# A change to a kernel

A Trainium2 kernel in Tile for eight cores. Each change is traced through the code before it is run; then its result is given, and at the end why.

## The inputs

From the reference program:

~~~python
kernel_name = 'mk_adaln_d1_jaxref_r8_7c14a1'
~~~

The reference program's inputs, by name, type and shape, before any split over the cores:

~~~text
L0_attn_x: bfloat16 [8, 512, 128]
L0_attn_A: bfloat16 [64, 64]
L0_attn_Bw: bfloat16 [64, 128]
L0_attn_Bb: bfloat16 [64]
L0_attn_Cw: bfloat16 [128, 64]
L0_attn_Cb: bfloat16 [128]
L0_attn_Dw: bfloat16 [128, 128]
L0_attn_Db: bfloat16 [128]
L0_attn_W_ih: bfloat16 [384, 128]
L0_attn_b_ih: bfloat16 [384]
L0_attn_W_hh: bfloat16 [384, 128]
L0_attn_b_hh: bfloat16 [384]
L0_attn_proj_w: bfloat16 [128, 128]
L0_attn_proj_b: bfloat16 [128]
L0_attn_gate_w: bfloat16 [2, 128]
L0_attn_gate_b: bfloat16 [2]
L0_ffn_gate_w: bfloat16 [8, 128]
L0_ffn_w1: bfloat16 [8, 128, 512]
L0_ffn_b1: bfloat16 [8, 512]
L0_ffn_w2: bfloat16 [8, 512, 128]
L0_ffn_b2: bfloat16 [8, 128]
L0_c: bfloat16 [8, 128]
L0_wmod: bfloat16 [128, 768]
~~~

## The kernel

This version passes the check below.

~~~python
from contextlib import ExitStack
from concourse import mybir
import concourse.bass as bass
from concourse.masks import make_identity
F32 = mybir.dt.float32
BF = mybir.dt.bfloat16
F16 = mybir.dt.float16
I32 = mybir.dt.int32
AF = mybir.ActivationFunctionType
ALU = mybir.AluOpType
AX = mybir.AxisListType
ET = mybir.EngineType
CORES = ("core_a", "core_b", "hbm")
T = 512
D = 128
NG = 13
WU = 64
C = 8
NJ = 32
TOL_G = 2.0 ** -5
TOL_S = 2.0 ** -4
def input_shard_spec():
    return {"L0_attn_x": (CORES, None, None), "L0_c": (CORES, None)}
def kernel(tc, ins, outs):
    nc = tc.nc
    out = outs[0]
    g = lambda n: ins["L0_attn_" + n]
    te, ve, se, gp, sy = nc.tensor, nc.vector, nc.scalar, nc.gpsimd, nc.sync
    with ExitStack() as ctx:
        cp = ctx.enter_context(tc.tile_pool(name="const", bufs=1))
        wk = ctx.enter_context(tc.tile_pool(name="work", bufs=2))
        pp = ctx.enter_context(tc.tile_pool(name="psum", bufs=1, space=bass.MemoryType.PSUM))
        def bank(tag, shape, dt=F32):
            return pp.tile(shape, dt, name=tag, tag=tag)
        def toks(i, off=0):
            lo = off + 256 * (i // 2) + i % 2
            return slice(lo, lo + 255, 2)
        def load(eng, name, shape, src):
            t = cp.tile(shape, BF, name=name)
            dst = t[:].rearrange("p (a b) d -> p a (b d)", b=2) if name == "x" else t[:]
            eng.dma_start(out=dst, in_=src)
            return t
        order = tc.manual_schedule(engines={ET.PE, ET.Activation, ET.DVE, ET.Pool})
        order.__enter__()
        zer = cp.tile([128, 4, 128], F16, name="zer")
        ve.memset(zer[:], 0.0)
        eps = cp.tile([128, 1], F32, name="eps")
        ve.memset(eps[:], 1e-5)
        x = load(sy, "x", [128, 4, D], ins["L0_attn_x"][0].rearrange("(a p b) d -> p a b d", p=128, b=2).rearrange("p a b d -> p a (b d)"))
        wmod = load(gp, "wmod", [128, 768], ins["L0_wmod"][:, :])
        wih = load(se, "wih", [128, 3, D], g("W_ih")[:, :].rearrange("(c p) d -> p c d", p=128))
        ccol = load(sy, "ccol", [128, 1], ins["L0_c"][0].unsqueeze(1))
        se.preload_act_table_set("natural_log_exp_and_others")
        whh = load(se, "whh", [128, 3, D], g("W_hh")[:, :].rearrange("(c p) d -> p c d", p=128))
        bih = load(sy, "bih", [1, 384], g("b_ih")[:].unsqueeze(0))
        bhh = load(sy, "bhh", [1, 384], g("b_hh")[:].unsqueeze(0))
        sBw = load(sy, "sBw", [64, D], g("Bw")[:, :])
        sA = load(sy, "sA", [64, 2, 64], g("A")[:, :].unsqueeze(1).to_broadcast([64, 2, 64]))
        bbr = load(sy, "bbr", [1, 2, 64], g("Bb")[:].unsqueeze(0).unsqueeze(0).to_broadcast([1, 2, 64]))
        idb = cp.tile([128, 128], BF, name="idb")
        make_identity(nc, idb[:])
        sDw = load(sy, "sDw", [128, D], g("Dw")[:, :])
        sPw = load(sy, "sPw", [128, D], g("proj_w")[:, :])
        sCw = load(sy, "sCw", [128, 2, 64], g("Cw")[:, :].unsqueeze(1).to_broadcast([128, 2, 64]))
        sgw = load(sy, "sgw", [2, D], g("gate_w")[:, :])
        cbr = load(sy, "cbr", [1, D], g("Cb")[:].unsqueeze(0))
        dbr = load(sy, "dbr", [1, D], g("Db")[:].unsqueeze(0))
        pbr = load(sy, "pbr", [1, D], g("proj_b")[:].unsqueeze(0))
        gbr = load(sy, "gbr", [1, 2], g("gate_b")[:].unsqueeze(0))
        fgw = load(sy, "fgw", [8, D], ins["L0_ffn_gate_w"][:, :])
        b1r = load(sy, "b1r", [32, D], ins["L0_ffn_b1"][:, :].rearrange("e (c p) -> (e c) p", p=128))
        b2r = load(sy, "b2r", [8, D], ins["L0_ffn_b2"][:, :])
        w2 = load(sy, "w2", [128, 32, D], ins["L0_ffn_w2"][:, :, :].rearrange("e (c p) h -> p (e c) h", p=128))
        w1 = load(sy, "w1", [128, 8, 512], ins["L0_ffn_w1"][:, :, :].rearrange("e h f -> h e f"))
        ones = cp.tile([1, D], BF, name="ones")
        gp.memset(ones[:], 1.0)
        idh = cp.tile([128, 128], F16, name="idh")
        gp.tensor_copy(idh[:], idb[:])
        atb = cp.tile([128, 128], BF, name="atb")
        gp.memset(atb[:], 0.0)
        bxp = cp.tile([128, WU + 256], F16, name="bxp")
        gp.memset(bxp[0:64, 0:WU], 0.0)
        G = [cp.tile([128, T + 2], F16, name=f"G{i}") for i in range(2)]
        for t_ in G:
            gp.memset(t_[:, 0:2], 0.0)
        GL = G[(NG - 1) % 2]
        INJ = cp.tile([128, 4, 4, 128], F16, name="INJ")
        nw = cp.tile([128, 192], F16, name="nw")
        idf = cp.tile([128, 128], F32, name="idf")
        w8 = cp.tile([128, 8], F32, name="w8")
        oneb = cp.tile([128, 1], BF, name="oneb")
        nid = nw[:, 64:192]
        gp.memset(nw[:], 0.0)
        gp.tensor_scalar(nid, idh[:], -1.0, None, ALU.mult)
        gp.tensor_copy(idf[:], idb[:])
        for e in range(8):
            gp.memset(w8[:, e:e + 1], float(8 - e))
        gp.memset(oneb[:], 1.0)
        hT = cp.tile([128, T], F16, name="hT")
        wihT = cp.tile([128, 3, D], BF, name="wihT")
        whhT = cp.tile([128, 3, D], BF, name="whhT")
        bwT = cp.tile([128, 64], BF, name="bwT")
        oW = cp.tile([128, 3, D], F16, name="oW")
        cwT, dwT, pwT = oW[:, 0, :], oW[:, 1, :], oW[:, 2, :]
        gwT = cp.tile([128, 2], BF, name="gwT")
        fb_ = cp.tile([128, 40], F32, name="fb_")
        fgT, b1T = fb_[:, 0:8], fb_[:, 8:40]
        modc = cp.tile([128, 4], F32, name="modc")
        bcol = cp.tile([128, 5], F32, name="bcol")
        gab = cp.tile([128, 2, D], F32, name="gab")
        gaB, gbB = gab[:, 0, :], gab[:, 1, :]
        gx = cp.tile([128, 4, 2], F32, name="gx")
        ybr = cp.tile([1, 2, D], F16, name="ybr")
        w2g = cp.tile([128, 32, D], BF, name="w2g")
        b2g = cp.tile([8, D], F16, name="b2g")
        S = cp.tile([128, 256], F16, name="S")
        Sw = cp.tile([128, NJ], F16, name="Sw")
        Shi = cp.tile([128, 256], BF, name="Shi")
        Slo = cp.tile([128, 256], BF, name="Slo")
        st = cp.tile([128, 4, 6], F32, name="st")
        mv = cp.tile([128, 4, 2], F32, name="mv")
        sd = cp.tile([128, 4], F32, name="sd")
        rs = cp.tile([128, 4], F32, name="rs")
        xn = cp.tile([128, 4, D], F16, name="xn")
        csb = cp.tile([128, 128], F16, name="csb")
        cc_ = cp.tile([128, 3], F32, name="cc_")
        def keep_clock(n):
            warm = bank("X3", [128, 512])
            for _ in range(n):
                te.matmul(warm[:], zer[:, 0, :], zer[:].rearrange("p a b -> p (a b)"), start=True, stop=True)
        keep_clock(8)
        wtp = bank("ZA", [128, 3, D], BF)
        for k in range(3):
            te.transpose(wtp[:, k, :], wih[:, k, :], idb[:])
        for i in range(4):
            ve.bn_stats(st[:, i, :], x[:, i, :])
        ve.tensor_scalar(cc_[:, 0:1], ccol[:], -80.0, None, ALU.max)
        for i in range(4):
            ve.bn_aggr(mv[:, i, :], st[:, i, :])
        se.activation(cc_[:, 1:2], cc_[:, 0:1], AF.Exp, scale=-1.0)
        se.activation(sd[:], mv[:, :, 1], AF.Ln, bias=eps[:])
        ve.tensor_scalar(cc_[:, 1:2], cc_[:, 1:2], 1.0, None, ALU.add)
        ve.reciprocal(cc_[:, 2:3], cc_[:, 1:2])
        ve.tensor_scalar(csb[:], ccol[:].to_broadcast([128, 128]), cc_[:, 2:3], None, ALU.mult)
        se.activation(rs[:], sd[:], AF.Exp, scale=-0.5)
        se.copy(wihT[:], wtp[:])
        se.preload_act_table_set("silu_and_others")
        keep_clock(4)
        mcp = bank("X0", [128, 16])
        xtp = bank("ZB", [128, T], F16)
        for k, j in enumerate((1, 0, 4, 3)):
            te.matmul(mcp[:, k:k + 1], wmod[:, j * D:(j + 1) * D], csb[:, 0:1], start=True, stop=True)
        for i in range(4):
            ve.tensor_scalar(xn[:, i, :], x[:, i, :], mv[:, i, 0:1], rs[:, i:i + 1], ALU.subtract, ALU.mult)
            te.transpose(xtp[:, i * D:(i + 1) * D], xn[:, i, :], idh[:])
        ve.tensor_copy(modc[:], mcp[:, 0:4])
        ve.tensor_scalar(modc[:, 0:4:2], mcp[:, 0:4:2], 1.0, None, ALU.add)
        mcq = bank("X1", [128, 16])
        for k in range(3):
            te.matmul(mcq[:, k:k + 1], bih[:, k * D:(k + 1) * D], ones[:, 0:1], start=True, stop=k == 2)
            if k < 2:
                te.matmul(mcq[:, k:k + 1], bhh[:, k * D:(k + 1) * D], ones[:, 0:1], start=False, stop=True)
        te.matmul(mcq[:, 3:4], bhh[:, 256:384], ones[:, 0:1], start=True, stop=True)
        te.matmul(mcq[:, 4:5], bbr[:].rearrange("o a b -> o (a b)"), ones[:, 0:1], start=True, stop=True)
        stp = bank("s1", [128, 128], BF)
        te.transpose(stp[:, 64:128], sBw[:], idb[0:64, 0:64])
        te.transpose(stp[:, 0:64], sA[:].rearrange("m a k -> m (a k)"), idb[0:64, 0:64])
        ile = lambda ap: ap.rearrange("d (q p) -> d p q", q=2)
        two = lambda ap: ap.rearrange("d (p q) -> d p q", q=2)
        ve.tensor_scalar(two(hT[:, 0:256]), ile(xtp[:, 0:256]), modc[:, 0:1], modc[:, 1:2], ALU.mult, ALU.add)
        se.activation(two(hT[:, 256:512]), ile(xtp[:, 256:512]), AF.Identity, bias=modc[:, 1:2], scale=modc[:, 0:1])
        ve.tensor_copy(bcol[:], mcq[:, 0:5])
        ve.tensor_scalar(bcol[:, 3:4], mcq[:, 3:4], 0.5, None, ALU.mult)
        ve.tensor_copy(bwT[:], stp[:, 64:128])
        def gate_in(h, k, tag):
            ip = bank(tag, [128, 256])
            te.matmul(ip[:], wihT[:, k, :], hT[:, 256 * h:256 * h + 256], start=True, stop=True)
            dst = INJ[:, 2 * h:2 * h + 2, k + 1, :]
            src = ip[:].rearrange("p (s t) -> p s t", s=2)
            if k == 1:
                ve.tensor_scalar(dst, src, bcol[:, k:k + 1], None, ALU.add)
            else:
                se.activation(dst, src, AF.Identity, bias=bcol[:, k:k + 1])
        gate_in(0, 0, "X1")
        gate_in(0, 1, "X2")
        bp = bank("s0", [128, WU + 256])
        te.matmul(bp[0:64, 0:256], bwT[:], hT[:, 0:256], start=True, stop=True)
        te.matmul(bp[64:128, :], bwT[:], hT[:, 256 - WU:512], start=True, stop=True)
        ve.tensor_scalar(bxp[64:128, :], bp[64:128, :], bcol[64:128, 4:5], None, ALU.add)
        se.activation(bxp[0:64, WU:], bp[0:64, 0:256], AF.Identity, bias=bcol[0:64, 4:5])
        gate_in(0, 2, "X3")
        ve.tensor_scalar(INJ[:, :, 0, :], zer[:], bcol[:, 3:4], None, ALU.add)
        ve.tensor_copy(atb[0:64, 0:64], stp[0:64, 0:64])
        ve.tensor_copy(atb[64:128, 64:128], stp[64:128, 0:64])
        wtq = bank("ZA", [128, 3, D], BF)
        for k in range(3):
            te.transpose(wtq[:, k, :], whh[:, k, :], idb[:])
        gate_in(1, 0, "X0")
        gate_in(1, 1, "X1")
        gate_in(1, 2, "X2")
        ve.tensor_copy(whhT[:, 0:2, :], wtq[:, 0:2, :])
        ve.tensor_scalar(whhT[:, 2, :], wtq[:, 2, :], 0.5, None, ALU.mult)
        order.__exit__(None, None, None)
        order = tc.manual_schedule(engines={ET.DVE, ET.Pool})
        order.__enter__()
        state = [None]
        step_no = [-WU]
        live = {}
        def ssm_pe():
            s = step_no[0]
            if s >= C:
                return
            p = bank(f"s{s % 2}", [128, NJ])
            i0 = WU + s
            te.matmul(p[:], idh[:], bxp[:, i0:i0 + 8 * (NJ - 1) + 1:8], start=True, stop=state[0] is None)
            if state[0] is not None:
                te.matmul(p[:], atb[:], state[0], start=False, stop=True)
            live["p"] = p
        def ssm_act():
            s = step_no[0]
            if s >= C:
                return
            step_no[0] += 1
            if s >= 0:
                o = S[:, s:s + 8 * (NJ - 1) + 1:8]
            elif s == -1:
                o = Sw[:]
            else:
                o = wk.tile([128, NJ], F16, name="ss")[:]
            se.activation(o, live["p"][:], AF.Silu)
            state[0] = o
        X = {}
        Z = [bank(z_, [128, 4, 128]) for z_ in ("ZA", "ZB")]
        U = {}
        NU = 4 * NG
        zt = [[cp.tile([128, 130], F16, name=f"z{j}_{q}") for q in range(2)] for j in range(4)]
        for j in range(4):
            for q in range(2):
                gp.memset(zt[j][q][:, 0:2], 0.0)
        def unit(u):
            if u not in U:
                j = u % 4
                U[u] = {q: wk.tile([128, 128], F16, name=f"{q}{j}")[:] for q in ("tr", "tz", "zc", "pm", "nn")}
                U[u]["z"] = zt[j][(u // 4) % 2]
            return U[u]
        def zr(u, q):
            return Z[(u + 1 + q) % 2][:, 2 * ((u % 4) // 2) + q, :]
        def pe_inj(u):
            if 4 <= u < NU:
                if u % 4 not in X:
                    X[u % 4] = bank(f"X{u % 4}", [128, 2, 128])
                te.matmul(X[u % 4][:], idh[:], INJ[:, u % 4, 0:2, :], start=True, stop=False, skip_group_check=True)
        def pe_w(u):
            if 4 <= u < NU:
                k, j = u // 4, u % 4
                hp = G[(k - 1) % 2][:, 128 * j + 1:128 * j + 129]
                te.matmul(X[j][:, 1, :], whhT[:, 0, :], hp, start=False, stop=False, skip_group_check=True)
                te.matmul(X[j][:, 0, :], whhT[:, 2, :], hp, start=False, stop=True, skip_group_check=True)
        def pe_wz(u):
            if 4 <= u < NU:
                k, j = u // 4, u % 4
                hp = G[(k - 1) % 2][:, 128 * j + 1:128 * j + 129]
                te.matmul(zr(u, 0), idh[:], INJ[:, j, 2, :], start=True, stop=False, skip_group_check=True)
                te.matmul(zr(u, 0), whhT[:, 1, :], hp, start=False, stop=True, skip_group_check=True)
        def act_r(u):
            if u < NU:
                j, t_ = u % 4, unit(u)
                se.activation(t_["tr"], X[j][:, 1, :] if u >= 4 else INJ[:, j, 1, :], AF.Tanh, scale=0.5)
        def act_z(u):
            if u < NU:
                j, t_ = u % 4, unit(u)
                se.activation(t_["tz"], zr(u, 0) if u >= 4 else INJ[:, j, 2, :], AF.Tanh, scale=0.5)
        def pool_z(u):
            if u < NU:
                t_ = unit(u)
                gp.tensor_scalar(t_["zc"], t_["tz"], -0.5, 0.5, ALU.mult, ALU.add)
                gp.tensor_scalar(t_["z"][:, 2:130], t_["tz"], 0.5, 0.5, ALU.mult, ALU.add)
        def dve_pm(u):
            if u < NU:
                j, t_ = u % 4, unit(u)
                ve.scalar_tensor_tensor(t_["pm"], t_["tr"], 1.0, X[j][:, 0, :] if u >= 4 else INJ[:, j, 0, :], ALU.add, ALU.mult)
        def pe_pm(u):
            if u < NU:
                te.matmul(zr(u, 1), idh[:], INJ[:, u % 4, 3, :], start=True, stop=False, skip_group_check=True)
                te.matmul(zr(u, 1), idh[:], unit(u)["pm"], start=False, stop=True, skip_group_check=True)
        def act_n(u):
            if u < NU:
                se.activation(unit(u)["nn"], zr(u, 1), AF.Tanh)
        def dve_b(u):
            if 0 <= u:
                t_, lo = unit(u), 128 * (u % 4)
                ve.tensor_tensor(G[(u // 4) % 2][:, lo + 2:lo + 130], t_["zc"], t_["nn"], ALU.mult)
        def dve_scan(u):
            if 0 <= u:
                g_ = G[(u // 4) % 2][:, 128 * (u % 4) + 1:128 * (u % 4) + 130]
                ve.tensor_tensor_scan(g_, unit(u)["z"][:, 1:130], g_, 0.0, ALU.mult, ALU.add)
        extra = {}
        def later(n, f):
            extra.setdefault(n, []).append(f)
        ab = cp.tile([128, 256], F32, name="ab")
        sg = cp.tile([128, 256], F32, name="sg")
        gt = cp.tile([128, 4, 2], F32, name="gt")
        cd = cp.tile([1, D], F32, name="cd")
        mbp = bank("X3", [128, 256])
        te.matmul(mbp[:, 0:128], csb[:], wmod[:, 256:384], start=True, stop=True)
        te.matmul(mbp[:, 128:256], csb[:], wmod[:, 640:768], start=True, stop=True)
        tw = bank("X2", [128, 512], BF)
        te.transpose(tw[:, 384:386], sgw[:], idb[0:2, 0:2])
        te.transpose(tw[:, 0:128], sCw[:].rearrange("f a s -> f (a s)"), idb[:])
        te.transpose(tw[:, 128:256], sDw[:], idb[:])
        te.transpose(tw[:, 256:384], sPw[:], idb[:])
        te.transpose(tw[:, 386:394], fgw[:], idb[0:8, 0:8])
        te.transpose(tw[:, 394:426], b1r[:], idb[0:32, 0:32])
        def prep_gate():
            p = bank("X3", [128, 4, 2])
            for i in range(4):
                te.matmul(p[:, i, :], hT[:, toks(i)], gwT[:], start=True, stop=False)
                te.matmul(p[:, i, :], ones[:], gbr[:], start=False, stop=True)
            se.activation(gt[:], p[:], AF.Tanh, scale=0.5)
        def prep(n):
            if n == -2:
                ve.tensor_scalar(ab[:], mbp[:], -1.0, 0.25, ALU.mult, ALU.max)
                ve.tensor_copy(gwT[:], tw[:, 384:386])
            elif n == -1:
                ve.tensor_tensor(ab[:], mbp[:], ab[:], ALU.max)
                ve.tensor_scalar(sg[:], mbp[:], 0.0, 2.0, ALU.is_ge, ALU.mult)
                prep_gate()
            elif n == 0:
                ve.scalar_tensor_tensor(gab[:].rearrange("p a d -> p (a d)"), sg[:], -1.0, ab[:], ALU.add, ALU.mult)
            elif n == 1:
                ve.tensor_tensor(oW[:], tw[:, 0:384].rearrange("p (a d) -> p a d", a=3),
                                 gab[:, 0:1, :].to_broadcast([128, 3, D]), ALU.mult)
                ve.tensor_copy(fb_[:], tw[:, 386:426])
            elif n == 8:
                ve.tensor_scalar(gx[:], gt[:], 0.5, 0.5, ALU.mult, ALU.add)
                ve.tensor_tensor(cd[:], cbr[:], dbr[:], ALU.add)
            elif n == 12:
                ve.tensor_tensor(ybr[:, 0, :], cd[:], gab[0:1, 0, :], ALU.mult)
            elif n == 16:
                ve.tensor_tensor(ybr[:, 1, :], pbr[:], gab[0:1, 0, :], ALU.mult)
            elif n == 20:
                ve.tensor_tensor(b2g[:], b2r[:], gab[0:8, 1, :], ALU.mult)
        def split_s():
            gp.tensor_copy(Shi[:], S[:])
            gp.tensor_tensor(Slo[:], S[:], Shi[:], ALU.subtract)
        okt = cp.tile([128, 3], F32, name="okt")
        okb = cp.tile([128, 3], BF, name="okb")
        junk = cp.tile([128, 256], F16, name="junk")
        def seams():
            dsp = bank("s1", [128, NJ])
            te.matmul(dsp[:], idh[:], Sw[:], start=True, stop=False, skip_group_check=True)
            te.matmul(dsp[:, 1:NJ], nid, S[:, 7:8 * (NJ - 1):8], start=False, stop=False, skip_group_check=True)
            te.matmul(dsp[:, 0:1], nw[:, 0:128], S[:, 255:256], start=False, stop=True, skip_group_check=True)
            se.activation(junk[:, 0:NJ], dsp[:], AF.Square, scale=1.0 / TOL_S, accum_out=okt[:, 2:3])
        def change(h):
            a_, b_ = G[(NG - 2) % 2], G[(NG - 1) % 2]
            p = live.setdefault("chg", None) or bank("s0", [128, T])
            live["chg"] = p
            sl = slice(2 + 256 * h, 258 + 256 * h)
            te.matmul(p[:, 256 * h:256 * h + 256], idh[:], a_[:, sl], start=True, stop=False, skip_group_check=True)
            te.matmul(p[:, 256 * h:256 * h + 256], nid, b_[:, sl], start=False, stop=True, skip_group_check=True)
        def measure():
            for h in range(2):
                se.activation(junk[:], live["chg"][:, 256 * h:256 * h + 256], AF.Square, scale=1.0 / TOL_G, accum_out=okt[:, h:h + 1])
        for u in range(3):
            act_r(u)
            act_z(u)
            pool_z(u)
        for n in range(-2, NU):
            dve_b(n)
            dve_pm(n + 2)
            pe_pm(n + 2)
            if n >= 0:
                act_r(n + 3)
            if "second" in live:
                live.pop("second")
                ssm_act()
            ssm_pe()
            pe_wz(n + 3)
            if n + 5 >= 8:
                pe_inj(n + 5)
            act_n(n + 2)
            ssm_act()
            if n >= 0:
                act_z(n + 3)
                pool_z(n + 3)
            prep(n)
            dve_scan(n)
            if n < 4:
                pe_inj(n + 4)
            pe_w(n + 4)
            if n % 3 == 1 or n < 4:
                ssm_pe()
                live["second"] = True
            for f in extra.get(n, []):
                f()
            if step_no[0] == C and "second" not in live:
                step_no[0] += 1
                split_s()
                seams()
            if n == 4 * (NG - 1) - 1:
                change(0)
                change(1)
                measure()
        assert step_no[0] > C
        ve.tensor_scalar(okb[:], okt[:], 1.0, None, ALU.is_le)
        for e in range(8):
            gp.tensor_tensor(w2g[:, 4 * e:4 * e + 4, :], w2[:, 4 * e:4 * e + 4, :],
                             gbB.unsqueeze(1).to_broadcast([128, 4, D]), ALU.mult)
        order.__exit__(None, None, None)
        tot = bank("s1", [1, 1])
        for q in range(3):
            te.matmul(tot[:], okb[:, q:q + 1], oneb[:], start=q == 0, stop=q == 2)
        flag = cp.tile([1, 1], I32, name="flag")
        se.preload_act_table_set("natural_log_exp_and_others")
        se.copy(flag[:], tot[:])
        fr = nc.values_load(flag[0:1, 0:1], min_val=0, max_val=384)
        with tc.If(fr < 384):
            fb = cp
            bxf = fb.tile([64, T], F32, name="bxf")
            pb = bank("s0", [64, T])
            te.matmul(pb[:], bwT[:], hT[:], start=True, stop=True)
            ve.tensor_scalar(bxf[:], pb[:], bcol[0:64, 4:5], None, ALU.add)
            atf = fb.tile([64, 64], F32, name="atf")
            ve.tensor_copy(atf[:], atb[0:64, 0:64])
            wf = fb.tile([128, 3, D], F32, name="wf")
            ve.tensor_copy(wf[:], whhT[:])
            IC = fb.tile([128, 4, T], F16, name="IC")
            for q in range(4):
                ve.tensor_copy(IC[:, q, :].rearrange("p (s t) -> p s t", s=4), INJ[:, :, q, :])
            hs = fb.tile([64, 1], F32, name="hs")
            ve.memset(hs[:], 0.0)
            hr = fb.tile([128, 1], F32, name="hr")
            ve.memset(hr[:], 0.0)
            Sf = fb.tile([64, T], F32, name="Sf")
            with tc.For_i(0, T) as t:
                at = bass.ds(t, 1)
                cin = fb.tile([128, 4], F32, name="cin")
                ve.tensor_copy(cin[:], IC[:, :, at].rearrange("p a o -> p (a o)"))
                bx1 = fb.tile([64, 1], F32, name="bx1")
                ve.tensor_copy(bx1[:], bxf[:, at])
                pu = bank("s1", [64, 1])
                te.matmul(pu[:], atf[:], hs[:], start=True, stop=True)
                pg = bank("X0", [128, 4])
                for k in range(3):
                    te.matmul(pg[:, k:k + 1], wf[:, k, :], hr[:], start=True, stop=True)
                se.activation(hs[:], pu[:], AF.Silu, bias=bx1[:])
                ve.tensor_copy(Sf[:, at], hs[:])
                pre = fb.tile([128, 3], F32, name="pre")
                ve.tensor_tensor(pre[:, 0:1], pg[:, 0:1], cin[:, 1:2], ALU.add)
                ve.tensor_tensor(pre[:, 1:2], pg[:, 1:2], cin[:, 2:3], ALU.add)
                ve.tensor_tensor(pre[:, 2:3], pg[:, 2:3], cin[:, 0:1], ALU.add)
                tg = fb.tile([128, 2], F32, name="tg")
                se.activation(tg[:], pre[:, 0:2], AF.Tanh, scale=0.5)
                nv = fb.tile([128, 1], F32, name="nv")
                ve.scalar_tensor_tensor(nv[:], tg[:, 0:1], 1.0, pre[:, 2:3], ALU.add, ALU.mult)
                nt = fb.tile([128, 1], F32, name="nt")
                se.activation(nt[:], nv[:], AF.Tanh, bias=cin[:, 3:4])
                zz = fb.tile([128, 1], F32, name="zz")
                ve.tensor_scalar(zz[:], tg[:, 1:2], 0.5, 0.5, ALU.mult, ALU.add)
                df = fb.tile([128, 1], F32, name="df")
                ve.tensor_tensor(df[:], hr[:], nt[:], ALU.subtract)
                ve.scalar_tensor_tensor(hr[:], df[:], zz[:], nt[:], ALU.mult, ALU.add)
                ve.tensor_copy(GL[:, bass.ds(t + 2, 1)], hr[:])
            fhi = fb.tile([64, T], BF, name="fhi")
            ve.tensor_copy(fhi[:], Sf[:])
            flo = fb.tile([64, T], BF, name="flo")
            ve.tensor_tensor(flo[:], Sf[:], fhi[:], ALU.subtract)
            for o, i_ in ((Shi, fhi), (Slo, flo)):
                ve.tensor_copy(o[0:64, :], i_[:, 0:256])
                sy.dma_start(out=o[64:128, :], in_=i_[:, 256:512])
        x1 = cp.tile([128, 4, D], F32, name="x1")
        xn2 = cp.tile([128, 4, D], F32, name="xn2")
        h2f = cp.tile([128, T], F32, name="h2f")
        h2b = cp.tile([128, T], BF, name="h2b")
        selw = cp.tile([128, 4, 8], F32, name="selw")
        sel16 = cp.tile([128, 4, 8], F16, name="sel16")
        acc = cp.tile([128, 4, D], F32, name="acc")
        mine = cp.tile([128, 4, D], BF, name="mine")
        every = [cp.tile([128, 8, 256], BF, name=f"every{q}") for q in range(2)]
        y1 = [bank("ZA", [128, 2, D]), bank("X3", [128, 2, D])]
        y2 = bank("ZB", [128, 4, D])
        for q in range(2):
            te.matmul(y1[q][:], ones[:], ybr[:, 0:1, :].to_broadcast([1, 2, D]), start=True, stop=False, skip_group_check=True)
        te.matmul(y2[:], ones[:], ybr[:, 1:2, :].to_broadcast([1, 4, D]), start=True, stop=False, skip_group_check=True)
        s2 = cp.tile([128, 4, 6], F32, name="s2")
        m2 = cp.tile([128, 4, 2], F32, name="m2")
        d2 = cp.tile([128, 4], F32, name="d2")
        r2 = cp.tile([128, 4], F32, name="r2")
        for i in range(4):
            hf = i // 2
            rows = slice(64 * hf, 64 * hf + 64)
            te.matmul(y1[i // 2][:, i % 2, :], hT[:, toks(i)], dwT, start=False, stop=False, skip_group_check=True)
            te.matmul(y1[i // 2][:, i % 2, :], Shi[rows, i % 2:256:2], oW[rows, 0, :], start=False, stop=False, skip_group_check=True)
            te.matmul(y1[i // 2][:, i % 2, :], Slo[rows, i % 2:256:2], oW[rows, 0, :], start=False, stop=True, skip_group_check=True)
        t1s = cp.tile([128, 4, D], F32, name="t1s")
        for i in range(4):
            ve.scalar_tensor_tensor(t1s[:, i, :], y1[i // 2][:, i % 2, :], gx[:, i, 0:1], x[:, i, :], ALU.mult, ALU.add)
        for i in range(4):
            te.matmul(y2[:, i, :], GL[:, toks(i, 2)], pwT, start=False, stop=True, skip_group_check=True)
        h2p = [bank("X0", [128, 256]), bank("X1", [128, 256])]
        for hf in range(2):
            for i in (2 * hf, 2 * hf + 1):
                ve.scalar_tensor_tensor(x1[:, i, :], y2[:, i, :], gx[:, i, 1:2], t1s[:, i, :], ALU.mult, ALU.add)
                ve.bn_stats(s2[:, i, :], x1[:, i, :])
                ve.bn_aggr(m2[:, i, :], s2[:, i, :])
            hh = slice(2 * hf, 2 * hf + 2)
            se.activation(d2[:, hh], m2[:, hh, 1], AF.Ln, bias=eps[:])
            se.activation(r2[:, hh], d2[:, hh], AF.Exp, scale=-0.5)
            for q, i in enumerate((2 * hf, 2 * hf + 1)):
                ve.tensor_scalar(xn2[:, i, :], x1[:, i, :], m2[:, i, 0:1], r2[:, i:i + 1], ALU.subtract, ALU.mult)
                te.transpose(h2p[hf][:, q * D:(q + 1) * D], xn2[:, i, :], idf[:])
            sl = slice(hf * 256, hf * 256 + 256)
            se.activation(h2b[:, sl], h2p[hf][:], AF.Identity, bias=modc[:, 3:4], scale=modc[:, 2:3])
            ve.tensor_scalar(h2f[:, sl], h2p[hf][:], modc[:, 2:3], modc[:, 3:4], ALU.mult, ALU.add)
        def gating(hf):
            hh = slice(2 * hf, 2 * hf + 2)
            t8 = lambda nm: cp.tile([128, 2, 8], F32, name=f"{nm}{hf}")
            t1_ = lambda nm: cp.tile([128, 2], F32, name=f"{nm}{hf}")
            bc = lambda v: v[:].unsqueeze(2).to_broadcast([128, 2, 8])
            lp = bank("X3", [128, 2, 8])
            for q in range(2):
                i = 2 * hf + q
                te.matmul(lp[:, q, :], h2f[:, i * D:(i + 1) * D], fgT, start=True, stop=True)
            mx, sm, ew, em = (t1_(q) for q in ("mx", "sm", "ew", "em"))
            dl, ex, eq, oh = (t8(q) for q in ("dl", "ex", "eq", "oh"))
            ve.tensor_reduce(mx[:], lp[:], AX.X, ALU.max)
            ve.tensor_tensor(dl[:], lp[:], bc(mx), ALU.subtract)
            se.activation(ex[:], dl[:], AF.Exp)
            ve.scalar_tensor_tensor(eq[:], dl[:], 0.0, w8[:].unsqueeze(1).to_broadcast([128, 2, 8]), ALU.is_ge, ALU.mult)
            ve.tensor_reduce(em[:], eq[:], AX.X, ALU.max)
            ve.tensor_tensor(oh[:], eq[:], bc(em), ALU.is_equal)
            ve.tensor_reduce(sm[:], ex[:], AX.X, ALU.add)
            ve.reciprocal(ew[:], sm[:])
            ve.tensor_tensor(selw[:, hh, :], oh[:], bc(ew), ALU.mult)
            gp.tensor_copy(sel16[:, hh, :], selw[:, hh, :])
            swp = bank("X3", [8, 256], F16)
            for q in range(2):
                te.transpose(swp[:, q * D:(q + 1) * D], sel16[:, 2 * hf + q, :], idh[:])
            swT = cp.tile([8, 256], F16, name=f"swT{hf}")
            ve.tensor_copy(swT[:], swp[:])
            b2p = bank("X3", [128, 2, D])
            for q in range(2):
                te.matmul(b2p[:, q, :], swT[:, q * D:(q + 1) * D], b2g[:], start=True, stop=True)
            ve.tensor_tensor(acc[:, hh, :], b2p[:], x1[:, hh, :], ALU.add)
        nev = [0]
        def expert(hf, e):
            sl = slice(hf * 256, hf * 256 + 256)
            hid = wk.tile([128, 4, 256], BF, name="hid", bufs=3)
            for c in range(4):
                u = bank(("X0", "X1", "X2", "s0", "s1")[nev[0] % 5], [128, 256])
                te.matmul(u[:], w1[:, e, c * D:(c + 1) * D], h2b[:, sl], start=True, stop=True)
                col = b1T[:, 4 * e + c:4 * e + c + 1]
                if nev[0] % 3 == 2:
                    ve.tensor_scalar(hid[:, c, :], u[:], col, 0.0, ALU.add, ALU.max)
                else:
                    se.activation(hid[:, c, :], u[:], AF.Relu, bias=col)
                nev[0] += 1
            o = bank(("ZA", "ZB")[e % 2], [128, 2, D])
            for q in range(2):
                i = 2 * hf + q
                for c in range(4):
                    te.matmul(o[:, q, :], hid[:, c, q * D:(q + 1) * D], w2g[:, 4 * e + c, :], start=c == 0, stop=c == 3)
                dst = mine if e == 7 else acc
                ve.scalar_tensor_tensor(dst[:, i, :], o[:, q, :], selw[:, i, e:e + 1], acc[:, i, :], ALU.mult, ALU.add)
        for hf in range(2):
            gating(hf)
            for e in range(8):
                expert(hf, e)
            with tc.collective(replica_groups=[list(range(8))], shared_outs=[every[hf][:]], sems=1) as cc:
                (recv,) = cc.sems
                cc.remote_dma_broadcast_einops(every[hf][:], mine[:, 2 * hf:2 * hf + 2, :].rearrange("p n d -> p (n d)"),
                                               remote_sem=recv, repeat="R p f -> S p R f")
                cc.wait_inc(recv, 16, acquire=[every[hf][:]])
            sy.dma_start(out=out[:, hf * 256:hf * 256 + 256, :].rearrange("r (p n) d -> p r (n d)", p=128),
                         in_=every[hf][:])
~~~

## The check

Each version is built for the chip and then run in the instruction-level simulator with its race detector on. The run must end, and the outputs must be finite and agree with the reference within bounds. A version can fail by a data race, a semaphore race, a deadlock, NaN or inf, wrong values, a read of memory that it has not written, or a refusal by the build. The simulator fills memory that was never written with NaN and refuses most reads of bytes that still belong to an earlier tile. Tile gives a tile its slot at its first write; tiles of one tag take their slots in the order in which the code first writes them, while other ready work may be reordered; a deadlock over slots is found when the kernel is built.

## Change 1, to the kernel above

~~~diff
--- before.py
+++ after.py
@@ -312,10 +312,10 @@
         te.transpose(tw[:, 386:394], fgw[:], idb[0:8, 0:8])
         te.transpose(tw[:, 394:426], b1r[:], idb[0:32, 0:32])
         def prep_gate():
-            p = bank("X3", [128, 4, 2])
+            p = bank("s0", [128, 4, 2])
+            te.matmul(p[:], ones[:], gbr[:].unsqueeze(1).to_broadcast([1, 4, 2]), start=True, stop=False, skip_group_check=True)
             for i in range(4):
-                te.matmul(p[:, i, :], hT[:, toks(i)], gwT[:], start=True, stop=False)
-                te.matmul(p[:, i, :], ones[:], gbr[:], start=False, stop=True)
+                te.matmul(p[:, i, :], hT[:, toks(i)], gwT[:], start=False, stop=True, skip_group_check=True)
             se.activation(gt[:], p[:], AF.Tanh, scale=0.5)
         def prep(n):
             if n == -2:
@@ -324,14 +324,15 @@
             elif n == -1:
                 ve.tensor_tensor(ab[:], mbp[:], ab[:], ALU.max)
                 ve.tensor_scalar(sg[:], mbp[:], 0.0, 2.0, ALU.is_ge, ALU.mult)
-                prep_gate()
             elif n == 0:
                 ve.scalar_tensor_tensor(gab[:].rearrange("p a d -> p (a d)"), sg[:], -1.0, ab[:], ALU.add, ALU.mult)
             elif n == 1:
                 ve.tensor_tensor(oW[:], tw[:, 0:384].rearrange("p (a d) -> p a d", a=3),
                                  gab[:, 0:1, :].to_broadcast([128, 3, D]), ALU.mult)
                 ve.tensor_copy(fb_[:], tw[:, 386:426])
-            elif n == 8:
+            elif n == 18:
+                prep_gate()
+            elif n == 24:
                 ve.tensor_scalar(gx[:], gt[:], 0.5, 0.5, ALU.mult, ALU.add)
                 ve.tensor_tensor(cd[:], cbr[:], dbr[:], ALU.add)
             elif n == 12:
~~~

### Trace

1. Diff, line by line.
- `prep_gate`: the PSUM tag moves from "X3" to "s0", shape [128, 4, 2]. One bias matmul with `gbr` broadcast to [1, 4, 2] opens the bank, and four matmuls then add with `start=False`.
- `n == -1`: the call `prep_gate()` is removed.
- `n == 18`: a new branch that calls `prep_gate()`.
- `n == 8` becomes `n == 24`: the branch writes `gx` (from `gt`) and `cd` (from `cbr`, `dbr`).
- The `n == 12` branch below it is unchanged.

2. New bias matmul. Stationary `ones[:]` is [1, 128] BF. Moving `gbr[:].unsqueeze(1).to_broadcast([1, 4, 2])` gives 1 partition and 8 columns with a zero step, which is a read. The output is 128 x 8 fp32, or 32 bytes of a 2 KiB bank. Both operands start at partition 0 and sit in SBUF. `gbr` is loaded long before. The operands are legal.

3. Does accumulation still give h·gw + gb? `start=True` on `p[:]` clears the bank's bits and sets them on all 8 columns. Each of i = 0..3 then writes columns 2i, 2i+1 with `start=False`. By the Trainium skill's page on PSUM, a matmul without the first flag adds where the bit is set. Matmuls complete in program order, so each pair of columns ends as bias plus product, once. The sum is unchanged.

4. Is bank "s0" free at n = 18? The SSM alternates `f"s{s % 2}"` from s = -64. For n = -2..3 two steps are issued per trip (12), and later trips issue one, plus one when n % 3 == 1. From n = 4 to 17 there are 14 + 5 (4, 7, 10, 13, 16) = 19, so 31 steps precede n = 18 and its own is s = -64 + 31 = -33, tag s1. In that trip `ssm_pe()` and `ssm_act()` both precede `prep(n)`. The extra step of n = 16 is consumed at n = 17, and 18 % 3 = 0 adds none. The newest s0 tile is s = -34, whose Silu was already issued. The gate tile takes the slot after that release, and s = -32 takes it after the gate's Tanh. No instruction in this chain needs a later one, so there is no cycle over slots.

5. Does the vacated "X3" matter? `mbp` is read at n = -2 and n = -1. The next X3 tile is unit 7's, first written by `pe_inj(7)` at n = 3. The gate tile between them is gone, and the remaining order mbp, unit 7 is plain. Tile tracks the release through the readers of `mbp`, so this closes.

6. Is `gt` ready for `gx`? `gt` is written by the Tanh at n = 18 and read at n = 24, in trace order. `gwT` is written at n = -2, before its n = 18 reader. `gx` is first read after the loop, in `t1s`. This chain closes.

7. Who reads `cd`, and when? The writer is `ve.tensor_tensor(cd[:], cbr[:], dbr[:], ALU.add)`, now in the branch `elif n == 24`. The reader is `ve.tensor_tensor(ybr[:, 0, :], cd[:], gab[0:1, 0, :], ALU.mult)`, in `elif n == 12`. The loop is `for n in range(-2, NU)` with NU = 52, so trip 12 comes twelve trips before trip 24. The textual order of the branches does not matter, since each trip takes one branch.

8. Could anything reorder or pre-write it? `cd = cp.tile([1, D], F32, name="cd")` only names the tile, and a search of the printed code finds no other write to `cd`. DVE is held in program order by `manual_schedule(engines={ET.DVE, ET.Pool})`, so the multiply precedes the add. Tile sees the read first and cannot make it depend on a later write; the later add becomes a write after a read. Before the change the writer was at n = 8, ahead of 12.

9. Consequence. The read at n = 12 takes 128 fp32 values from a tile with no first write, and therefore with no written bytes under that name. If the run went on, NaN fill would enter `ybr[:, 0, :]`, then `y1` and the outputs. The read itself comes earlier than any such spread.

10. Weighing. The bank move, the accumulation order and the delayed `gt` hold. The read of `cd` ahead of its only write occurs on every schedule, and is met first, as an unwritten read. A NaN report or a build refusal is the less likely label for the same event. The forecast is failure by a read of never-written memory.

Verdict before the run: it reads memory that it has not written, or goes out of bounds (chance of passing: 2 in 100).

### Result

The version read memory that it had not written, or went out of bounds.

~~~text
concourse.bass_interp.WorkerFailure: Worker process crashed during simulation: 1 (exit code 1), 2 (exit code 1), 3 (exit code 1), 4 (exit code 1), 5 (exit code 1), 6 (exit code 1), 7 (exit code 1), 8 (exit code 1)
Worker 1 raised RuntimeError: Attempt to read data for sbuf tensor cd_338 (id: 79) accessed memory that's uninitialized
(The other workers' errors are in this exception's `raised`, and on stderr.)
~~~

## Trying a fix

Steps 7 to 9 of the trace found this fault. The message's `cd_338` is the tile `cd`, [1, D] fp32 in SBUF: trip 12 multiplies it into `ybr[:, 0, :]`, while its only write now waits for trip 24. All eight workers stop on it. The add has to precede trip 12; `gx` can stay late.

~~~diff
--- before.py
+++ after.py
@@ -331,9 +331,10 @@
                                  gab[:, 0:1, :].to_broadcast([128, 3, D]), ALU.mult)
                 ve.tensor_copy(fb_[:], tw[:, 386:426])
+            elif n == 8:
+                ve.tensor_tensor(cd[:], cbr[:], dbr[:], ALU.add)
             elif n == 18:
                 prep_gate()
             elif n == 24:
                 ve.tensor_scalar(gx[:], gt[:], 0.5, 0.5, ALU.mult, ALU.add)
-                ve.tensor_tensor(cd[:], cbr[:], dbr[:], ALU.add)
             elif n == 12:
                 ve.tensor_tensor(ybr[:, 0, :], cd[:], gab[0:1, 0, :], ALU.mult)
~~~

The add returns to trip 8, where it ran before the change, so `cd` is written before trip 12 reads it. `gt` is written at trip 18 and `gx` at trip 24, before `t1s`. The remaining risk is the gate's new bank s0, between the Silu of s = -34 and the matmul of s = -32, and its shared bias group; both look closed. Nothing else reads `gx` or `cd` early, so a pass is expected. Chance of passing: 93 in 100.

The patched version passed the check.

The run confirms that the early add cures the fault and that the late gate on bank "s0", which it ran too, passes; the patched version was not run on a chip. The patch adds no more order than the read needs. Of the change it gives up only the later place of the add to `cd`; `prep_gate()` stays at trip 18 and `gx` at trip 24. The code shows no other place to mend.

## Why change 1 failed

The rule comes from the check's text: a version can fail by a read of memory that it has not written. In this kernel, Tile draws a read's dependency on a write only if that write is traced before the read. In the passing kernel the branch `elif n == 8` protected these lines, since 8 precedes 12.

A chip would be harmed (not run): the code shows `ybr[:, 0, :]` taking whatever those SBUF bytes held, times `gab[0:1, 0, :]`, in place of `Cb` plus `Db` times the same row, and the result enters both `y1` tiles.

The trace in hindsight. The forecast was right, and by the real cause. Steps 7 and 8 decided it, and both hold.

Recounted: six trips of two SSM steps give 12, trips 4 to 17 give 14 + 5 = 19, so trip 18 issues s = -64 + 31 = -33, on "s1"; NU = 4 × 13 = 52; the first later "X3" tile is unit 7's at n = 3. All agree.

The doubts of steps 3 to 6 (accumulation onto the broadcast bias, "s0" at 18, the vacated "X3", `gt` before `gx`) are settled for the simulator by the patched version, which keeps those lines and passes.

To carry over. When a step-numbered branch is moved to a later trip, check each statement in it separately: a statement that shared the branch for convenience may feed a reader in a trip now earlier than its writer.
